# A change to a kernel

A Trainium2 kernel in raw Bass. Each change is traced through the code before it is run; then its result is given, and at the end why.

## The inputs

From the reference program:

~~~python
kernel_name = 'mk_audio_tower_d2_tok_audfeat1024_r4_a8d014'
~~~

The reference program's inputs, by name, type and shape:

~~~text
x: float32 [64, 32, 125]
L0_tok_W: float32 [256, 512]
L0_attn_W_qkv: float32 [256, 4096]
L0_attn_W_out: float32 [2048, 256]
L0_ffn_router_w: float32 [256, 8]
L0_ffn_w1: float32 [8, 256, 704]
L0_ffn_v1: float32 [8, 256, 704]
L0_ffn_w2: float32 [8, 704, 256]
L0_ffn_bias: float32 [256]
L1_attn_w_attn: float32 [256, 768]
L1_attn_b_attn: float32 [768]
L1_attn_la_attn: float32 [256, 16]
L1_attn_lb_attn: float32 [16, 768]
L1_attn_w_proj: float32 [256, 256]
L1_attn_b_proj: float32 [256]
L1_attn_la_proj: float32 [256, 16]
L1_attn_lb_proj: float32 [16, 256]
L1_attn_kv_scale: float32 []
L1_attn_kv_zero_point: float32 []
L1_ffn_W1: float32 [1024, 256]
L1_ffn_b1: float32 [1024]
L1_ffn_W2: float32 [256, 1024]
L1_ffn_b2: float32 [256]
~~~

## The kernel

This version passes the check below. Parts that the changes do not touch are left out, as marked.

~~~python
from contextlib import ExitStack
import concourse.bass as bass
from concourse import mybir
F32 = mybir.dt.float32
BF16 = mybir.dt.bfloat16
I32 = mybir.dt.int32
U32 = mybir.dt.uint32
ALU = mybir.AluOpType
ACT = mybir.ActivationFunctionType
AX = mybir.AxisListType
RMAX = bass.bass_isa.ReduceOp.max
P = 128
B, S, D = 64, 15, 256
T = B * S
NC = 2
TC = T // NC
GRP = 4 * S
NG = T // GRP
GC = NG // NC
GP = 64
NT = T // 120
DK = D // P
KT_TOK = 512 // P
NPAIR = 8
HD0 = 64
NE, F = 8, 704
WE_COLS = DK * 2 * F + 6 * D
W2_AT = DK * 2 * F
EPS = 1e-5
MAGIC = 1.5 * 2.0 ** 23
TOPK = 2
NH1, HD1 = 16, 16
NU = NT // 2
LORA, LORA_SCALE = 16, 2.0
H1 = 1024
HM = H1 // P
NSLOT = (TOPK * T) // P + NE - 1
FH = F // 2
TT = 120
LOGITS_LESS, CHOSEN = 2, 12
def build(nc, a, out, stop=9):
    ctx = ExitStack()
    with ctx:
        def sb(name, shape, dt=F32):
            return ctx.enter_context(nc.sbuf_tensor(name, shape, dt))
        def sem(name):
            return ctx.enter_context(nc.semaphore(name))
        ps = ctx.enter_context(nc.psum_tensor("ps", [P, 8, 512], F32))
# ... lines 49 to 52 left out
        ident = sb("ident", [P, P])
        mean_w = sb("mean_w", [P, P])
        eps = sb("eps", [P, 1])
        rstd = sb("rstd", [TT, NC, 4])
# ... lines 57 to 59 left out
        def cut(n0, n):
            return arena[:, n0:n0 + n]
        QT_AT, KT_AT, PT_AT, V_AT, OT_AT, S_AT = 0, 1920, 2880, 3840, 5888, 7808
        MASK_AT, WQKV_AT, WOUT_AT = 9856, 10816, 11840
# ... lines 64 to 78 left out
        hs = nc.dram_tensor("hs", (T, D), F32, kind="Internal").ap()
        ys = nc.dram_tensor("ys", (TOPK * T + NSLOT * P, D), F32, kind="Internal").ap()
# ... lines 81 to 89 left out
        def small(n0, n, rows=TT):
            return arena[0:rows, 6528 + n0:6528 + n0 + n]
# ... lines 92 to 117 left out
        ROUTE_COLS = TT + 2 * NE * NE + NSLOT + TOPK * NT + P
        route_const = cut(7808, ROUTE_COLS)[0:TT]
        dump_row = cut(7808 + ROUTE_COLS, NSLOT)
        before = route_const[:, 0:TT]
# ... lines 122 to 136 left out
        def lay(n0, n):
            return wide[:, n0:n0 + n]
# ... lines 139 to 151 left out
        w_down_q = lay(33280, 1024).bitcast(BF16).rearrange("p (k n) -> p k n", k=HM)
        stat1 = cut(3840, 384).rearrange("p (u s n) -> p u s n", u=NU, s=3)
        b_q = lay(34304, 2)
        q_stat = lay(34496, 64)
# ... lines 156 to 182 left out
        turned_to_slots, rows_in_set, rows_out_set, experts_set = (
            sem("turned_to_slots"), sem("rows_in_set"), sem("rows_out_set"), sem("experts_set"))
# ... lines 185 to 192 left out
        late_zeroed = sem("late_zeroed")
        proj1_done, qk1_copied, k1_step, k1_set = (
            sem("proj1_done"), sem("qk1_copied"), sem("k1_step"), sem("k1_set"))
        v1_done, v1_biased, v1_step, v1_copied = sem("v1_done"), sem("v1_biased"), sem("v1_step"), sem("v1_copied")
        inv_set = sem("inv_set")
        s1_done, s1_masked, s1_max, s1_less = sem("s1_done"), sem("s1_masked"), sem("s1_max"), sem("s1_less")
        s1_less_pool, prob1_last = sem("s1_less_pool"), sem("prob1_last")
        exp1_done, sum1_done, rec1_done, prob1_set = sem("exp1_done"), sem("sum1_done"), sem("rec1_done"), sem("prob1_set")
        t1_done, pt1_copied, pv1_done, ot1_copied = sem("t1_done"), sem("pt1_copied"), sem("pv1_done"), sem("ot1_copied")
# ... lines 202 to 209 left out
        def less1(u):
            return (s1_less_pool, u) if u in (1, 2) else (s1_less, 1 if u == 0 else 2)
        def bank(b, n=TC):
            return ps[:, b, 0:n]
        def ln_pe(pe, l, c, wait_h):
            wait_h(pe, c)
            if l == 0 and c == 0:
                pe.wait_ge(ones_set, 3)
            for k in range(DK):
                mm = pe.matmul(bank(4 + c), mean_w[:, :], h[:, k, c * TC:(c + 1) * TC],
                               start=(k == 0), stop=(k == DK - 1))
            mm.then_inc(ln_mean, 1)
        def ln_pe_var(pe, l, c):
            pe.wait_ge(ln_sq_set, 2 * l + c + 1)
            for t in range(4):
                for k in range(DK):
                    mm = pe.matmul(ps[0:TT, 6 + c, t:t + 1], ln_sq[:, c, k, t * TT:(t + 1) * TT], mean_w[:, 0:1],
                                   start=(k == 0), stop=(k == DK - 1))
            mm.then_inc(ln_var, 1)
        def ln_pe_spread(pe, l, c):
            if l == 0 and c == 0:
                pe.wait_ge(ident_in, 16)
            pe.wait_ge(ln_rs_set, 2 * l + c + 1)
            for t in range(4):
                mm = pe.matmul(ps[:, 6 + c, t * TT:(t + 1) * TT], rstd[:, c, t:t + 1].broadcast_to([TT, P]),
                               ident[0:TT, 0:TT], start=True, stop=True)
            mm.then_inc(ln_spread, 1)
        def ln_dve_center(dve, l, c, wait_h):
            wait_h(dve, c)
            dve.wait_ge(ln_mean, 2 * l + c + 1)
            dve.tensor_tensor(ln_xc[:, c, :, :], h[:, :, c * TC:(c + 1) * TC],
                              bank(4 + c).unsqueeze(1).broadcast_to([P, DK, TC]), ALU.subtract).then_inc(ln_xc_set, 1)
        def ln_dve_invert(dve, l, c):
            dve.wait_ge(ln_sd_set, 2 * l + c + 1)
            dve.reciprocal(rstd[:, c, :], rstd[:, c, :]).then_inc(ln_rs_set, 1)
        def ln_dve_scale(dve, l, c):
            dve.wait_ge(ln_spread, 2 * l + c + 1)
            if l == 0 and c == 0:
                dve.wait_ge(hn_zeroed, 1)
            for k in range(DK):
                norm_out = (hn_dense[:, k, c * TC:(c + 1) * TC].rearrange("p (g t) -> p g t", g=GC) if l % 2
                            else hn[:, k, c * GC:(c + 1) * GC, 0:GRP])
                i = dve.tensor_tensor(norm_out,
                                      ln_xc[:, c, k, :].rearrange("p (g t) -> p g t", g=GC),
                                      bank(6 + c).rearrange("p (g t) -> p g t", g=GC), ALU.mult)
            i.then_inc(hn_set, 1)
        def ln_act_square(act, l, c):
            act.wait_ge(ln_xc_set, 2 * l + c + 1)
            act.activation(ln_sq[:, c, :, :], ln_xc[:, c, :, :], ACT.Square).then_inc(ln_sq_set, 1)
        def ln_act_sqrt(act, l, c):
            act.wait_ge(ln_var, 2 * l + c + 1)
            act.activation(rstd[:, c, :], ps[0:TT, 6 + c, 0:4], ACT.Sqrt, bias=eps[0:TT, 0:1]).then_inc(ln_sd_set, 1)
        def added(n, m):
            return DK * NC + DK * n + m + 1
        def h_after_tok(eng, c):
            eng.wait_ge(h_added, DK * (c + 1))
        def h_after_att0(eng, c):
            eng.wait_ge(h_added, added(2 * (NPAIR - 1) + c, DK - 1))
        def h_after_moe(eng, c):
            eng.wait_ge(h_moe, DK * (c + 1))
        def h_after_att1(eng, c):
            eng.wait_ge(h_att1, DK * (c + 1))
        tables = iter(range(12))
        def load_table(act, function):
            n = next(tables)
            act.activation(probe[:, n:n + 1], eps[0:1, :], function)
# ... lines 276 to 289 left out
            def next_out_weights(i):
                sp.wait_ge(wo_done, 4 * i)
                sp.dma_start(w_out, a["w_out"][i]).then_inc(wout_in, 16)
            def next_weights(i):
                sp.wait_ge(qk_done, 6 * i)
                sp.dma_start(w_qkv, a["w_qkv"][i]).then_inc(wqkv_in, 16)
# ... lines 296 to 332 left out
        def _(pe):
# ... lines 334 to 346 left out
            def project_qk(i, c, first, banks):
                if c == 0:
                    pe.wait_ge(wqkv_in, 16 * i + 16)
                for n in range(3):
                    if not (first and c == 0 and n < 2):
                        if c == 0 or n == 2:
                            pe.wait_ge(qk_copied, 6 * i + 3 * c + n - 1)
                        else:
                            pe.wait_ge(v_copied[n], i + 1)
                    col = (n + 2) % 3 * P
# ... lines 357 to 360 left out
            def scores(i, c, first):
                pe.wait_ge(qk_copied, 6 * i + 3 * c + 3)
                for b in range(2):
                    if not (first and c == 0):
                        pe.wait_ge(s_masked, 4 * i + 2 * c - 1 + b)
                    for g in range(4):
                        mm = pe.matmul(ps[0:2 * GRP, 2 + b, g * 120:(g + 1) * 120],
                                       qT[:, c * GC + 4 * b + g, :, :].rearrange("p h q -> p (h q)"),
                                       kB[:, 4 * b + g, :, :].rearrange("p r k -> p (r k)"), start=True, stop=True)
                    mm.then_inc(s_done, 1)
            def values(i):
                for vb in range(2):
                    pe.wait_ge(qk_copied, 6 * i + 2 + vb)
                    for t in range(4):
                        for k in range(DK):
                            mm = pe.matmul(ps[:, 1 - vb, t * P:(t + 1) * P],
                                           hn[:, k, 8 * vb + 2 * t:8 * vb + 2 * t + 2, :],
                                           w_qkv[:, k, 3 * P:4 * P], start=(k == 0), stop=(k == DK - 1))
                    mm.then_inc(v_done, 1)
            def turn_probs(n, c, first=False):
                pe.wait_ge(prob_set, n + 1)
                for b in range(2):
                    if not first:
                        pe.wait_ge(pt_copied, 2 * n - 1 + b)
                        pe.wait_ge(h_added, added(n - 2, b))
                    for g in range(4):
                        mm = pe.transpose(ps[:, 4 + b, g * 120:(g + 1) * 120],
                                          sc[0:120, c, 4 * b + g, :, :], ident[0:120, 0:120])
                    mm.then_inc(t_done, 1)
            def weigh_values(i, n, c, first=False):
                pe.wait_ge(v_copied[c], i + 1)
                for b in range(2):
                    pe.wait_ge(pt_copied, 2 * n + b + 1)
                    if not first:
                        pe.wait_ge(ot_copied, 2 * n - 1 + b)
                    for g in range(4):
                        mm = pe.matmul(ps[:, 6 + b, g * 120:(g + 1) * 120], vB[:, c * GC + 4 * b + g, :],
                                       pT[:, 4 * b + g, :], start=True, stop=True)
                    mm.then_inc(pv_done, 1)
            def project_out(i, n, c, last=False):
                pe.wait_ge(ot_copied, 2 * n + 2)
                if c == 0:
                    pe.wait_ge(wout_in, 16 * i + 16)
                for m in range(DK):
                    if last:
                        pe.wait_ge(qk_copied, 6 * NPAIR)
                    else:
                        pe.wait_ge(pt_copied, 2 * n + 3 + m)
                    for k in range(2):
                        mm = pe.matmul(bank(m if last else 4 + m), w_out[:, k, m * P:(m + 1) * P],
                                       oT[:, k, c * TC:(c + 1) * TC], start=(k == 0), stop=(k == 1))
                    mm.then_inc(wo_done, 1)
            def pair(i, first=False):
                if first:
                    pe.wait_ge(hn_set, 1)
# ... lines 416 to 418 left out
                scores(i, 0, first)
                if not first:
                    project_out(i - 1, 2 * i - 2, 0)
                    weigh_values(i - 1, 2 * i - 1, 1)
                else:
                    pe.wait_ge(hn_set, 2)
                values(i)
                project_qk(i, 1, first, [1, 0, 1])
                turn_probs(2 * i, 0, first)
                scores(i, 1, first)
                if not first:
                    project_out(i - 1, 2 * i - 1, 1)
                weigh_values(i, 2 * i, 0, first)
            pair(0, first=True)
            with pe.Fori(1, NPAIR) as i:
                pair(i)
            turn_probs(2 * NPAIR - 1, 1)
            project_out(NPAIR - 1, 2 * NPAIR - 2, 0)
            weigh_values(NPAIR - 1, 2 * NPAIR - 1, 1)
            project_out(NPAIR - 1, 2 * NPAIR - 1, 1, last=True)
            for c in range(NC):
                ln_pe(pe, 1, c, h_after_att0)
            for c in range(NC):
                ln_pe_var(pe, 1, c)
                ln_pe_spread(pe, 1, c)
            pe.wait_ge(route_in, 32)
            for c in range(NC):
                pe.wait_ge(hn_set, 2 + c + 1)
                for t in range(4 * c, 4 * c + 4):
                    for k in range(DK):
                        mm = pe.matmul(ps[0:TT, 4, t * NE:(t + 1) * NE], hn_dense[:, k, t * TT:(t + 1) * TT],
                                       router[:, k, :], start=(k == 0), stop=(k == DK - 1))
                mm.then_inc(logits_done, 1)
            for t in range(NT):
                for k in range(DK):
                    mm = pe.transpose(ps[0:TT, t // 2, (t % 2) * D + k * P:(t % 2) * D + (k + 1) * P],
                                      hn_dense[:, k, t * TT:(t + 1) * TT], ident[:, :])
                if t % 2:
                    mm.then_inc(rows_turned, 1)
            pe.wait_ge(route_step, CHOSEN)
            pos = ps[0:TT, 5, 0:(NT + 1) * NE].rearrange("p (t e) -> p t e", e=NE)
            pe.matmul(pos, ones[:, :], chosen[:, NT, :].unsqueeze(1).broadcast_to([TT, NT + 1, NE]),
                      start=True, stop=False, skip_group_check=True)
            for t in range(NT):
                pe.matmul(pos[:, t + 1:NT + 1, :], ones[:, :],
                          chosen[:, t, :].unsqueeze(1).broadcast_to([TT, NT - t, NE]),
                          start=False, stop=False, skip_group_check=True)
            mm = pe.matmul(pos, before, chosen, start=False, stop=True, skip_group_check=True)
            mm.then_inc(count_done, 1)
            for i in range(TOPK * NT):
                if i % NT == 0:
                    pe.wait_ge(hot_set, i // NT + 1)
                mm = pe.matmul(ps[:, 6, 0:2 * NSLOT], row_hot[0:TT, i, :],
                               tile_hot[0:TT, i, :, :].rearrange("p w s -> p (w s)"),
                               start=(i == 0), stop=(i == TOPK * NT - 1))
            mm.then_inc(turned_to_slots, 1)
            def turn_rows(u, b):
                pe.wait_ge(x_loaded[b], 16 * u + 16)
                for k in range(DK):
                    mm = pe.transpose(ps[:, 7, k * P:(k + 1) * P], x_in_sb[:, b, k * P:(k + 1) * P], ident[:, :])
                mm.then_inc(x_turned, 1)
            def up(t, b, e, banks):
                for j in banks:
                    for k in range(DK):
                        mm = pe.matmul(bank(j, FH), x_T[:, b, k, :],
                                       experts[:, e, k * 2 * F + j * FH:k * 2 * F + (j + 1) * FH],
                                       start=(k == 0), stop=(k == DK - 1))
                    mm.then_inc(up_done, 1)
            def expert_at(t):
                return pe.value_load(expert_of[0:1, bass.ds(t, 1)], min_val=0, max_val=NE - 1)
            def turn_hidden(t, b, first=False):
                pe.wait_ge(hid_set, 2 * t + 2)
                if not first:
                    pe.wait_ge(hidT_a, t)
                    pe.wait_ge(hidT_b, t)
                for f in range(6):
                    n = min(P, F - f * P)
                    mm = pe.transpose(ps[0:n, 4 + f // 4, (f % 4) * P:(f % 4 + 1) * P],
                                      hid[:, b, f * P:f * P + n], ident[:, :])
                    if f in (3, 5):
                        mm.then_inc(hid_turned, 1)
            def down(t, b, first=False):
                e = expert_at(t)
                pe.wait_ge(hidT_a, t + 1)
                pe.wait_ge(hidT_b, t + 1)
                if first:
                    pe.wait_ge(rows_out_set, 1)
                else:
                    pe.wait_ge(y_copied, t)
                for f in range(6):
                    n = min(P, F - f * P)
                    mm = pe.matmul(bank(6, D), hid_T[0:n, b, f, :],
                                   experts[0:n, e, W2_AT + f * D:W2_AT + (f + 1) * D], start=(f == 0), stop=(f == 5))
                mm.then_inc(down_done, 1)
            def expert_tile(u, b, at=2):
                t = 2 * u + b
                e = expert_at(t)
                pe.wait_ge(x_copied, t + 1)
                if at > 0:
                    pe.wait_ge(gelu_done, 2 * t)
                up(t, b, e, (0, 1))
                if at > 0:
                    turn_hidden(t - 1, 1 - b, at == 1)
                up(t, b, e, (2, 3))
                if at != 3:
                    turn_rows(u + b, 1 - b)
                if at > 0:
                    down(t - 1, 1 - b, at == 1)
            pe.wait_ge(experts_set, 1)
            turn_rows(0, 0)
            expert_tile(0, 0, at=0)
            expert_tile(0, 1, at=1)
            with pe.Fori(1, NSLOT // 2 - 1) as u:
                expert_tile(u, 0)
                expert_tile(u, 1)
            expert_tile(NSLOT // 2 - 1, 0)
            expert_tile(NSLOT // 2 - 1, 1, at=3)
            turn_hidden(NSLOT - 1, 1)
            down(NSLOT - 1, 1)
            pe.wait_ge(att1_in, 48)
            for k in range(DK):
                for n in range(2):
                    pe.matmul(ps[:, 2 * k + n, 0:384], lora_att_a[:, k * P:(k + 1) * P],
                              lora_att_b[:, n * 384:(n + 1) * 384], start=True, stop=True)
                mm = pe.matmul(bank(4 + k, D), lora_proj_a[:, k * P:(k + 1) * P], lora_proj_b, start=True, stop=True)
            mm.then_inc(lora_done, 1)
            pe.wait_ge(lora_added, 1)
            for t in range(NT):
                pe.wait_ge(y_mixed, t + 1)
                for m in range(DK):
                    mm = pe.transpose(ps[:, 2 * (t // 4) + m, (t % 4) * TT:(t % 4 + 1) * TT],
                                      y_got[0:TT, 0, t, m * P:(m + 1) * P], ident[0:TT, 0:TT])
                mm.then_inc(y_turned, 1)
            for c in range(NC):
                ln_pe(pe, 2, c, h_after_moe)
            for c in range(NC):
                ln_pe_var(pe, 2, c)
                ln_pe_spread(pe, 2, c)
            def project_qk1(c):
                pe.wait_ge(hn_set, 4 + c + 1)
                for n in range(4):
                    if c == 1 and n >= 2:
                        pe.wait_ge(qk1_copied, 4 + n - 1)
                    for k in range(DK):
                        mm = pe.matmul(bank(n if c == 0 else 5 + 2 * (n % 2)), w_att[:, k, n * P:(n + 1) * P],
                                       hn[:, k, c * GC:(c + 1) * GC, 0:GRP], start=(k == 0), stop=(k == DK - 1))
                    mm.then_inc(proj1_done, 1)
            def values1(c):
                pe.wait_ge(hn_set, 4 + c + 1)
                for t in range(4 * c, 4 * c + 4):
                    if c == 1 and t % 2 == 0:
                        pe.wait_ge(v1_biased, t // 2 - 1)
                    for k in range(DK):
                        mm = pe.matmul(ps[:, 4 + 2 * (t // 2 % 2), (t % 2) * D:(t % 2 + 1) * D],
                                       hn[:, k, 2 * t:2 * t + 2, :], w_att[:, k, 2 * D:3 * D],
                                       start=(k == 0), stop=(k == DK - 1))
                    if t % 2:
                        mm.then_inc(v1_done, 1)
            def scores1(u):
                if u == 0:
                    pe.wait_ge(qk1_copied, 4)
                    pe.wait_ge(lay_zeroed, 3)
                pe.wait_ge(k1_set, u // 2 + 1)
                if u > 0:
                    pe.wait_ge(s1_masked, u)
                for n in range(8):
                    al, f, half = n // 4, n // 2 % 2, n % 2
                    g = 4 * u + 2 * al + half
                    for j in range(4):
                        at = (al * 2 + f) * 2 * GRP
                        mm = pe.matmul(ps[64 * half:64 * half + 64, j, at:at + 2 * GRP].rearrange("p (r k) -> p r k", r=2),
                                       q1[32 * j:32 * j + 32, f, g, :],
                                       k1[32 * j:32 * j + 32, :, f, g * GRP:(g + 1) * GRP], start=True, stop=True)
                mm.then_inc(s1_done, 1)
            def attend1(u):
                if u < NU - 1:
                    pe.wait_ge(prob1_set, u + 1)
                else:
                    pe.wait_ge(prob1_last, 1)
                for n in range(4):
                    if u == 0 and n < 2:
                        pe.wait_ge(v1_biased, 4)
                        pe.wait_ge(qk1_copied, 8)
                    else:
                        pe.wait_ge(pt1_copied, 4 * u + n - 1)
                    for i in range(4):
                        mm = pe.transpose(ps[:, 4 + n % 2, i * P:(i + 1) * P], sc1[u // 2][:, u % 2, i, n, :, :], ident[:, :])
                    mm.then_inc(t1_done, 1)
                pe.wait_ge(v1_copied, min(2, u // 2 + 1))
                pe.wait_ge(pt1_copied, 4 * u + 4)
                if u > 1:
                    pe.wait_ge(ot1_copied, u - 1)
                for f in range(DK):
                    for g in range(4):
                        for j in range(4):
                            mm = pe.matmul(ps[32 * j:32 * j + 32, 6 + u % 2, (4 * f + g) * GRP:(4 * f + g + 1) * GRP],
                                           v1B[:, 4 * u + g, 4 * f + j, :],
                                           pT1[:, u % 2, g // 2, 4 * f + j, (g % 2) * GP:(g % 2) * GP + GRP],
                                           start=True, stop=True)
                mm.then_inc(pv1_done, 1)
            def keep_warm(pe, n):
                if n:
                    pe.wait_ge(qk1_copied, 8)
                for _ in range(n):
                    pe.matmul(bank(7, P), mean_w[:, :], mean_w[:, :], start=True, stop=True)
            project_qk1(0)
            values1(0)
            scores1(0)
            project_qk1(1)
            scores1(1)
            values1(1)
            scores1(2)
            keep_warm(pe, 6)
            scores1(3)
            attend1(0)
            attend1(1)
            keep_warm(pe, 0)
            attend1(2)
            keep_warm(pe, 0)
            attend1(3)
            for c in range(NC):
                pe.wait_ge(ot1_copied, 2 * c + 2)
                if c == 0:
                    pe.wait_ge(s1_masked, NU)
                for m in range(DK):
                    for k in range(DK):
                        mm = pe.matmul(bank(2 * c + m), w_proj[:, k, m * P:(m + 1) * P], oT1[:, k, c * TC:(c + 1) * TC],
                                       start=(k == 0), stop=(k == DK - 1))
                    mm.then_inc(out1_done, 1)
            for c in range(NC):
                ln_pe(pe, 3, c, h_after_att1)
            for c in range(NC):
                ln_pe_var(pe, 3, c)
                ln_pe_spread(pe, 3, c)
            pe.wait_ge(w_q_set, 2)
            for n in range(NC * HM):
                c, m = n // HM, n % HM
                if m == 0:
                    pe.wait_ge(x_q_set, c + 1)
                if n >= 8:
                    pe.wait_ge(hid1_set, n - 7)
                for k in range(DK):
                    mm = pe.matmul(bank(n % 8), w_up_q[:, k, m * P:(m + 1) * P], x_q[:, k, c * TC:(c + 1) * TC],
                                   start=(k == 0), stop=(k == DK - 1))
                mm.then_inc(up1_done, 1)
            pe.wait_ge(hid1_set, HM * NC)
            for k in range(HM):
                pe.wait_ge(hid_q_set, k + 1)
                for c in range(NC):
                    for m in range(DK):
                        mm = pe.matmul(bank(2 * c + m), w_down_q[:, k, m * P:(m + 1) * P],
                                       hid_q[:, k, c * TC:(c + 1) * TC], start=(k == 0), stop=(k == HM - 1))
                        if k == HM - 1:
                            mm.then_inc(down1_done, 1)
        @block.scalar
        def _(act):
            act.wait_ge(ones_set, 3)
            load_table(act, ACT.Sqrt)
            for c in range(NC):
                ln_act_square(act, 0, c)
            for c in range(NC):
                ln_act_sqrt(act, 0, c)
            load_table(act, ACT.Exp)
            def copy_qk(i, c, first, banks):
                for n in range(3):
                    act.wait_ge(qk_done, 6 * i + 3 * c + n + 1)
                    if n == 0:
                        if first and c == 0:
                            act.wait_ge(keys_zeroed, 1)
                        else:
                            act.wait_ge(s_done, 4 * i + 2 * c)
                        for r in range(2):
                            ins = act.activation(kB[HD0 * r:HD0 * (r + 1), :, r, :],
                                                 ps[HD0 * r:HD0 * (r + 1), banks[n], 0:TC]
                                                 .rearrange("p (g k) -> p g k", g=GC), ACT.Copy)
                        ins.then_inc(qk_copied, 1)
                    else:
                        act.activation(qT[:, c * GC:(c + 1) * GC, n - 1, :],
                                       bank(banks[n]).rearrange("p (g q) -> p g q", g=GC), ACT.Copy,
                                       scale=HD0 ** -0.5).then_inc(qk_copied, 1)
            def copy_probs(n, first=False):
                for b in range(2):
                    act.wait_ge(t_done, 2 * n + b + 1)
                    if not first and b == 0:
                        act.wait_ge(pv_done, 2 * n)
                    act.activation(pT[:, 4 * b:4 * b + 4, :], bank(4 + b), ACT.Copy).then_inc(pt_copied, 1)
            def exps(i, c):
                act.wait_ge(s_less, 2 * i + c + 1)
                act.activation(sc[0:120, c, :, :, 0:GRP], sc[0:120, c, :, :, 0:GRP], ACT.Exp).then_inc(exp_done, 1)
            def copy_values(i, first):
                act.wait_ge(v_done, 2 * i + 1)
                if first:
                    act.wait_ge(blocks_zeroed, 1)
                else:
                    act.wait_ge(pv_done, 4 * i - 2)
                for half in range(2):
                    for r in range(2):
                        ins = act.activation(
                            vB[64 * r:64 * r + 64, half:8:2, 64 * r:64 * r + 64],
                            ps[64 * half:64 * half + 64, 1, 0:512].rearrange("p (t r d) -> p t r d", t=4, r=2)[:, :, r, :],
                            ACT.Copy)
                ins.then_inc(v_copied[0], 1)
            def copy_out(n, c):
                for b in range(2):
                    act.wait_ge(pv_done, 2 * n + b + 1)
                    t0 = c * TC + b * 4 * GRP
                    act.activation(oT[:, :, t0:t0 + 4 * GRP].rearrange("p h (g q) -> p g h q", g=4),
                                   bank(6 + b).rearrange("p (g h q) -> p g h q", g=4, h=2),
                                   ACT.Copy).then_inc(ot_copied, 1)
            def pair(i, first=False):
                copy_qk(i, 0, first, [0, 1, 0])
                if not first:
                    copy_probs(2 * i - 1)
                exps(i, 0)
                if not first:
                    copy_out(2 * i - 1, 1)
                copy_values(i, first)
                copy_qk(i, 1, first, [1, 0, 1])
                copy_probs(2 * i, first)
                exps(i, 1)
                copy_out(2 * i, 0)
            pair(0, first=True)
            with act.Fori(1, NPAIR) as i:
                pair(i)
            copy_probs(2 * NPAIR - 1)
            load_table(act, ACT.Sqrt)
            copy_out(2 * NPAIR - 1, 1)
            for c in range(NC):
                ln_act_square(act, 1, c)
            for c in range(NC):
                ln_act_sqrt(act, 1, c)
            load_table(act, ACT.Exp)
            act.wait_ge(route_step, LOGITS_LESS)
            act.activation(prob, prob, ACT.Exp).then_inc(route_exp, 1)
            load_table(act, ACT.Gelu)
            for n in range(NT // 2):
                act.wait_ge(rows_turned, n + 1)
                act.activation(hn_rows[0:TT, 2 * n:2 * n + 2, :], ps[0:TT, n, :], ACT.Copy).then_inc(rows_copied, 1)
            def copy_x(t, b):
                act.wait_ge(x_turned, t + 1)
                act.activation(x_T[:, b, :, :], bank(7, D), ACT.Copy).then_inc(x_copied, 1)
            def expert_tile(t, b, at=2):
                for j in range(2):
                    act.wait_ge(up_done, 4 * t + j + 1)
                    act.activation(hid[:, b, j * FH:(j + 1) * FH], bank(j, FH), ACT.Gelu).then_inc(gelu_done, 1)
                if at > 0:
                    copy_hidden(t - 1, 1 - b)
                if at != 3:
                    copy_x(t + 1, 1 - b)
            def copy_hidden(t, b):
                act.wait_ge(hid_turned, 2 * t + 1)
                act.activation(hid_T[:, b, 0:4, :], ps[:, 4, :], ACT.Copy).then_inc(hidT_a, 1)
            copy_x(0, 0)
            expert_tile(0, 0, at=0)
            expert_tile(1, 1, at=1)
            with act.Fori(1, NSLOT // 2 - 1) as u:
                expert_tile(2 * u, 0)
                expert_tile(2 * u + 1, 1)
            expert_tile(NSLOT - 2, 0)
            expert_tile(NSLOT - 1, 1, at=3)
            copy_hidden(NSLOT - 1, 1)
            load_table(act, ACT.Sqrt)
            for c in range(NC):
                ln_act_square(act, 2, c)
            for c in range(NC):
                ln_act_sqrt(act, 2, c)
            def copy_qk1(c):
                for n in range(4):
                    act.wait_ge(proj1_done, 4 * c + n + 1)
                    src = bank(n if c == 0 else 5 + 2 * (n % 2)).rearrange("p (g t) -> p g t", g=GC)
                    if n < 2:
                        act.activation(q1[:, n, c * GC:(c + 1) * GC, 0:GRP], src, ACT.Identity,
                                       bias=b_q[:, n:n + 1], scale=HD1 ** -0.5).then_inc(qk1_copied, 1)
                    else:
                        act.activation(kq[:, c, n - 2, :].rearrange("p (g t) -> p g t", g=GC), src, ACT.Identity,
                                       bias=b_qk[:, n:n + 1]).then_inc(qk1_copied, 1)
            def part_keys1(c):
                act.wait_ge(k1_step, 4 * c + 4)
                for r in range(2):
                    i = act.activation(k1[:, r, :, c * TC:(c + 1) * TC], kq[:, c, :, :], ACT.Copy,
                                       scale=parity[:, r:r + 1])
                i.then_inc(k1_set, 1)
            def copy_values1(c):
                act.wait_ge(v1_step, 4 * c + 4)
                act.wait_ge(lay_zeroed, 3)
                for half in range(2):
                    for r in range(2):
                        i = act.activation(
                            v1B[64 * r:64 * r + 64, GC * c + half:GC * (c + 1):2, :, HD1 * r:HD1 * (r + 1)],
                            v1[64 * half:64 * half + 64, 4 * c:4 * c + 4, :]
                            .rearrange("p t (n r d) -> p t n r d", r=2, d=HD1)[:, :, :, r, :], ACT.Copy)
                i.then_inc(v1_copied, 1)
            def exps1(u):
                act.wait_ge(*less1(u))
                part = sc1_rows[u // 2][:, u % 2, :, 0:GRP]
                act.activation(part, part, ACT.Exp).then_inc(exp1_done, 1)
            def copy_probs1(u):
                for n in range(4):
                    act.wait_ge(t1_done, 4 * u + n + 1)
                    act.activation(pT1[:, u % 2, n // 2, 4 * (n % 2):4 * (n % 2) + 4, :], ps[:, 4 + n % 2, :],
                                   ACT.Copy).then_inc(pt1_copied, 1)
            def copy_out1(u):
                act.wait_ge(pv1_done, u + 1)
                act.activation(oT1[:, :, u * 4 * GRP:(u + 1) * 4 * GRP], bank(6 + u % 2), ACT.Copy).then_inc(ot1_copied, 1)
            def copies1(u):
                copy_probs1(u)
                copy_out1(u)
            act.wait_ge(inv_set, 2)
            copy_qk1(0)
            part_keys1(0)
            copy_values1(0)
            load_table(act, ACT.Exp)
            copy_qk1(1)
            exps1(0)
            part_keys1(1)
            exps1(1)
            exps1(2)
            copies1(0)
            copy_probs1(1)
# ... lines 838 to 864 left out
        def _(dve):
            dve.memset(mean_w[:, :], 1.0 / D).then_inc(ones_set, 1)
            dve.memset(eps[:, :], EPS).then_inc(ones_set, 1)
            dve.memset(hn[:, :, :, GRP:GP], 0.0).then_inc(hn_zeroed, 1)
# ... lines 869 to 881 left out
            def rows(c):
                return sc[0:120, c, :, :, 0:GRP].rearrange("p g r k -> p (g r) k")
            def stat(c, n):
                return stat0[0:120, c, n, :].unsqueeze(2).broadcast_to([120, 2 * GC, GRP])
            def mask_and_max(i, c, first):
                n = 2 * i + c
                if first:
                    dve.wait_ge(mask0_in, 16)
                    dve.wait_ge(blocks_zeroed, 2)
                else:
                    dve.wait_ge(t_done, 2 * n - 2)
                for b in range(2):
# ... lines 894 to 902 left out
            def sums(i, c):
                n = 2 * i + c
                dve.wait_ge(exp_done, n + 1)
                dve.tensor_reduce(stat0[0:120, c, 1, :], rows(c), AX.X, ALU.add).then_inc(sum_done, 1)
                dve.wait_ge(sum_done, n + 1)
                dve.reciprocal(stat0[0:120, c, 2, :], stat0[0:120, c, 1, :]).then_inc(rec_done, 1)
            def copy_values(i, first):
                dve.wait_ge(v_done, 2 * i + 2)
                if first:
                    dve.wait_ge(blocks_zeroed, 1)
                else:
                    dve.wait_ge(pv_done, 4 * i)
                for half in range(2):
                    for r in range(2):
                        ins = dve.tensor_copy(
                            vB[64 * r:64 * r + 64, 8 + half:16:2, 64 * r:64 * r + 64],
                            ps[64 * half:64 * half + 64, 0, 0:512].rearrange("p (t r d) -> p t r d", t=4, r=2)[:, :, r, :])
                ins.then_inc(v_copied[1], 1)
            def add_out(i, c, last=False):
                n = 2 * i + c
                for m in range(DK):
                    dve.wait_ge(wo_done, 2 * n + m + 1)
                    part = h[:, m, c * TC:(c + 1) * TC]
                    dve.tensor_tensor(part, bank(m if last else 4 + m), part, ALU.add).then_inc(h_added, 1)
            def pair(i, first=False):
                mask_and_max(i, 0, first)
                if not first:
                    add_out(i - 1, 0)
                sums(i, 0)
                copy_values(i, first)
                mask_and_max(i, 1, first)
                if not first:
                    add_out(i - 1, 1)
                sums(i, 1)
            pair(0, first=True)
            with dve.Fori(1, NPAIR) as i:
                pair(i)
            add_out(NPAIR - 1, 0)
            add_out(NPAIR - 1, 1, last=True)
            for c in range(NC):
                ln_dve_center(dve, 1, c, h_after_att0)
# ... lines 944 to 947 left out
            def step(ins):
                nonlocal steps
                steps += 1
                ins.then_inc(route_step, 1)
                dve.wait_ge(route_step, steps)
            def over(x, axis, shape):
                return x.unsqueeze(axis).broadcast_to(shape)
# ... lines 955 to 1014 left out
            def add_moe(c):
                dve.wait_ge(y_turned, 4 * c + 4)
                for m in range(DK):
                    part = h[:, m, c * TC:(c + 1) * TC]
                    dve.scalar_tensor_tensor(part, bank(2 * c + m), moe_bias[:, m:m + 1], part,
                                             ALU.add, ALU.add).then_inc(h_moe, 1)
            def gate_values(t, b):
                for j in range(2):
                    dve.wait_ge(gelu_done, 2 * t + j + 1)
                    dve.wait_ge(up_done, 4 * t + j + 3)
                    part = hid[:, b, j * FH:(j + 1) * FH]
                    dve.tensor_tensor(part, bank(2 + j, FH), part, ALU.mult).then_inc(hid_set, 1)
            def copy_turned(t, b):
                dve.wait_ge(hid_turned, 2 * t + 2)
                dve.tensor_copy(hid_T[:, b, 4, :], ps[:, 5, 0:P])
                dve.tensor_copy(hid_T[0:F - 5 * P, b, 5, :], ps[0:F - 5 * P, 5, P:2 * P]).then_inc(hidT_b, 1)
            def copy_y(u, b, first=False):
                dve.wait_ge(down_done, 2 * u + b + 1)
                if not first:
                    dve.wait_ge(y_stored[b], 16 * u)
                dve.tensor_scalar(y_sb[:, b, :], bank(6, D), slot_gate[:, bass.ds(2 * u + b, 1)], None, ALU.mult)\
                    .then_inc(y_copied, 1)
            def expert_tile(u, b, first=False):
                copy_turned(2 * u + b - 1, 1 - b)
                gate_values(2 * u + b, b)
                copy_y(u + b - 1, 1 - b, first)
            gate_values(0, 0)
            expert_tile(0, 1, first=True)
            expert_tile(1, 0, first=True)
            expert_tile(1, 1)
            with dve.Fori(2, NSLOT // 2) as u:
# ... lines 1046 to 1074 left out
            for w, wide_w in enumerate((w_up, w_down)):
                dve.tensor_reduce(q_stat[:, w:w + 1], wide_w, AX.X, ALU.max, apply_absolute_value=True).then_inc(w_max, 1)
            def to_levels(x, steps, n):
                for s1, s2, op0, op1 in ((inv_scale, kv_zero, ALU.mult, ALU.add), (0.0, 255.0, ALU.max, ALU.min),
                                         (MAGIC, MAGIC, ALU.add, ALU.subtract),
                                         (kv_zero, kv_scale, ALU.subtract, ALU.mult)):
                    dve.tensor_scalar(x, x, s1, s2, op0, op1).then_inc(steps, 1)
                    n += 1
                    dve.wait_ge(steps, n)
            def bias_values1(c):
                for n in range(2):
                    dve.wait_ge(v1_done, 2 * c + n + 1)
                    dve.tensor_tensor(v1[:, 4 * c + 2 * n:4 * c + 2 * n + 2, :],
                                      ps[:, 4 + 2 * n, :].rearrange("p (t n) -> p t n", t=2),
                                      b_v.unsqueeze(1).broadcast_to([P, 2, D]), ALU.add).then_inc(v1_biased, 1)
            def keys1(c):
                dve.wait_ge(qk1_copied, 4 * c + 4)
                to_levels(kq[:, c, :, :], k1_step, 4 * c)
            def values1(c):
                dve.wait_ge(v1_biased, 2 * c + 2)
                to_levels(v1[:, 4 * c:4 * c + 4, :], v1_step, 4 * c)
            def rows1(u):
                return sc1_rows[u // 2][:, u % 2, :, 0:GRP]
            def stats1(u, n):
                return stat1[:, u, n, :].unsqueeze(2).broadcast_to([P, 2 * NH1, GRP])
            def mask_and_max1(u):
# ... lines 1101 to 1105 left out
                for j in range(4):
                    i = dve.tensor_tensor(
                        sc1_rows[u // 2][:, u % 2, 8 * j:8 * j + 8, 0:GRP],
                        bank(j).rearrange("p (n k) -> p n k", n=8),
                        mask1.unsqueeze(1).broadcast_to([P, 8, GRP]), ALU.add)
                i.then_inc(s1_masked, 1)
                dve.wait_ge(s1_masked, u + 1)
                dve.tensor_reduce(stat1[:, u, 0, :], rows1(u), AX.X, ALU.max).then_inc(s1_max, 1)
                if u not in (1, 2):
                    dve.wait_ge(s1_max, u + 1)
                    dve.tensor_tensor(rows1(u), rows1(u), stats1(u, 0), ALU.subtract).then_inc(s1_less, 1)
            def sums1(u):
                dve.wait_ge(exp1_done, u + 1)
                dve.tensor_reduce(stat1[:, u, 1, :], rows1(u), AX.X, ALU.add).then_inc(sum1_done, 1)
                dve.wait_ge(sum1_done, u + 1)
                dve.reciprocal(stat1[:, u, 2, :], stat1[:, u, 1, :]).then_inc(rec1_done, 1)
# ... lines 1122 to 1136 left out
            sums1(3)
            dve.wait_ge(rec1_done, NU)
            dve.tensor_tensor(rows1(NU - 1), rows1(NU - 1), stats1(NU - 1, 2), ALU.mult).then_inc(prob1_last, 1)
            dve.wait_ge(w_all, 1)
            dve.tensor_scalar(q_stat[:, 4:6], q_stat[:, 2:4], 1.0 / 127.0, 1e-8, ALU.mult, ALU.max).then_inc(w_step, 1)
# ... lines 1142 to 1157 left out
            for c in range(NC):
# ... lines 1159 to 1162 left out
                dve.tensor_reduce(q_stat[:, 12 + c:13 + c], part, AX.XY, ALU.max).then_inc(x_range, 1)
                dve.tensor_reduce(q_stat[:, 14 + c:15 + c], part, AX.XY, ALU.min, negate=True).then_inc(x_range, 1)
            def levels(at, all_reduced, step_sem, n):
                dve.wait_ge(all_reduced, 1)
                def col(i):
                    return q_stat[:, at + i:at + i + 1]
                def then(ins):
                    nonlocal n
                    n += 1
                    ins.then_inc(step_sem, 1)
                    dve.wait_ge(step_sem, n)
# ... lines 1174 to 1193 left out
            for n in range(HM):
# ... lines 1195 to 1197 left out
                dve.tensor_reduce(q_stat[:, 32 + n:33 + n], part, AX.XY, ALU.max)
                i = dve.tensor_reduce(q_stat[:, 40 + n:41 + n], part, AX.XY, ALU.min, negate=True)
            i.then_inc(hid_range, 1)
            dve.wait_ge(hid_range, 1)
# ... lines 1202 to 1231 left out
            def normalise(i, c):
                n = 2 * i + c
                pool.wait_ge(rec_done, n + 1)
                part = sc[0:120, c, :, :, 0:GRP].rearrange("p g r k -> p (g r) k")
                pool.tensor_tensor(part, part, stat0[0:120, c, 2, :].unsqueeze(2).broadcast_to([120, 2 * GC, GRP]),
                                   ALU.mult).then_inc(prob_set, 1)
# ... lines 1238 to 1240 left out
            def load_rows(t):
                pool.indirect_dma_start(
                    out=x_in_sb[:, t % 2, :], out_offset=None, in_=hs,
                    in_offset=bass.IndirectOffsetOnAxis(ap=row_in[:, t:t + 1], axis=0)).then_inc(x_loaded[t % 2], 16)
            def store_rows(t):
                pool.wait_ge(y_copied, t + 1)
                pool.indirect_dma_start(
                    out=ys, out_offset=bass.IndirectOffsetOnAxis(ap=row_out[:, t:t + 1], axis=0),
                    in_=y_sb[:, t % 2, :], in_offset=None).then_inc(y_stored[t % 2], 16)
# ... lines 1250 to 1268 left out
            def normalise1(u):
                pool.wait_ge(rec1_done, u + 1)
                part = sc1_rows[u // 2][:, u % 2, :, 0:GRP]
                pool.tensor_tensor(part, part, stat1[:, u, 2, :].unsqueeze(2).broadcast_to([P, 2 * NH1, GRP]),
                                   ALU.mult).then_inc(prob1_set, 1)
            def subtract_max1(u):
                pool.wait_ge(s1_max, u + 1)
                part = sc1_rows[u // 2][:, u % 2, :, 0:GRP]
                pool.tensor_tensor(part, part, stat1[:, u, 0, :].unsqueeze(2).broadcast_to([P, 2 * NH1, GRP]),
                                   ALU.subtract).then_inc(s1_less_pool, 1)
# ... lines 1279 to 1292 left out
def position_table():
    import numpy as np
    pos = np.arange(S, dtype=np.float32)[:, None]
    div = np.exp(np.arange(0, D, 2, dtype=np.float32) * np.float32(-(np.log(10000.0) / D)))
    pe = np.zeros((S, D), dtype=np.float32)
    pe[:, 0::2] = np.sin(pos * div)
    pe[:, 1::2] = np.cos(pos * div)
    return pe
def layer0_mask():
    import numpy as np
    slopes = (np.float64(2.0) ** (-2.0 ** -2.0)) ** np.arange(1, 33, dtype=np.float32)
    slopes = slopes.astype(np.float32)
    b, t = np.divmod(np.arange(GRP), S)
    seen = (b[:, None] == b[None, :]) & (t[:, None] >= t[None, :])
    rel = (t[None, :] - t[:, None]).astype(np.float32)
    m = np.empty((2, GRP, 16, GRP), np.float32)
    for hq in range(2):
        for kv in range(16):
            m[hq, :, kv, :] = np.where(seen, slopes[2 * kv + hq] * rel, np.float32(-1e30))
    return m.reshape(120, 8, 2, GRP)
def layer1_masks():
    import numpy as np
    b, t = np.divmod(np.arange(GRP), S)
    seen = (b[:, None] == b[None, :]) & (t[:, None] >= t[None, :])
    m = np.zeros((2, GP, GRP), np.float32)
    m[:, 0:GRP, :] = np.where(seen, np.float32(0), np.float32(-1e30))
    odd = (np.arange(P) // HD1) % 2
    return np.concatenate([np.stack([1 - odd, odd], axis=1).astype(np.float32), m.reshape(P, GRP)], axis=1)
def kernel(**inputs):
# ... lines 1322 to 1352 left out
    arrays["route_const"] = np.concatenate([
        (r120[:, None] < r120[None, :]).astype(np.float32), np.tile(row, (TT, 1)),
        (1 + TT * np.arange(TOPK * NT)[None, :] + r120[:, None]).astype(np.float32),
        np.tile(np.arange(P, dtype=np.float32), (TT, 1))], axis=1)
# ... lines 1357 to 1369 left out
    arrays["experts"] = np.concatenate([np.concatenate([w1, v1], axis=3).reshape(NE, P, DK * 2 * F),
                                        w2.reshape(NE, P, 6 * D)], axis=2)
    nc = bacc.Bacc("TRN2", target_bir_lowering=False, num_devices=1)
    sent, aps = {}, {}
    for name, x in arrays.items():
        x = np.ascontiguousarray(x)
        sent[name + "_dram"] = x
        aps[name] = nc.dram_tensor(name + "_dram", x.shape, mybir.dt.from_np(x.dtype), kind="ExternalInput").ap()
    out = nc.dram_tensor("out_dram", (P, DK, T), F32, kind="ExternalOutput").ap()
# ... lines 1379 to 1383 left out
~~~

## The check

Each version is built for the chip and then run in the instruction-level simulator with its race detector on. The run must end, and the outputs must be finite and agree with the reference within bounds. A version can fail by a data race, a semaphore race, a deadlock, NaN or inf, wrong values, a read of memory that it has not written, or a refusal by the build. The simulator fills memory that was never written with NaN and refuses most reads of bytes that still belong to an earlier tile.

## Change 1, to the kernel above

~~~diff
--- before.py
+++ after.py
@@ -616,11 +616,11 @@
                                            pT1[:, u % 2, g // 2, 4 * f + j, (g % 2) * GP:(g % 2) * GP + GRP],
                                            start=True, stop=True)
                 mm.then_inc(pv1_done, 1)
-            def keep_warm(pe, n):
-                if n:
-                    pe.wait_ge(qk1_copied, 8)
+            def keep_warm(pe, n, late=False):
+                if late:
+                    pe.wait_ge(s1_masked, NU)
                 for _ in range(n):
-                    pe.matmul(bank(7, P), mean_w[:, :], mean_w[:, :], start=True, stop=True)
+                    pe.matmul(bank(0 if late else 7, P), mean_w[:, :], mean_w[:, :], start=True, stop=True)
             project_qk1(0)
             values1(0)
             scores1(0)
@@ -628,13 +628,14 @@
             scores1(1)
             values1(1)
             scores1(2)
-            keep_warm(pe, 6)
+            pe.wait_ge(qk1_copied, 8)
+            keep_warm(pe, 8)
             scores1(3)
             attend1(0)
             attend1(1)
-            keep_warm(pe, 0)
+            keep_warm(pe, 16, late=True)
             attend1(2)
-            keep_warm(pe, 0)
+            keep_warm(pe, 6, late=True)
             attend1(3)
             for c in range(NC):
                 pe.wait_ge(ot1_copied, 2 * c + 2)
~~~

### Trace

1. The diff, hunk by hunk.
 - `keep_warm` gains `late=False`. Its inner `qk1_copied` wait is removed, a wait `s1_masked >= NU` applies when late, and the target is `bank(0, P)` when late or `bank(7, P)` otherwise.
 - After `scores1(2)`: an explicit `pe.wait_ge(qk1_copied, 8)`, then 8 filler matmuls to bank 7 in place of 6.
 - After `attend1(1)`: 0 fillers become 16 late ones on bank 0.
 - After `attend1(2)`: 0 fillers become 6 late ones on bank 0.
 - No increment is added. The only SBUF read is `mean_w`.

2. Constants. T = 64*15 = 960, NT = 8, NU = 4, TC = 480. The late wait is therefore `s1_masked >= 4`. The semaphore is incremented once per `mask_and_max1(u)`, on the j = 3 add, which suits `pe.wait_ge(s1_masked, u)` for u = 1, 2, 3. The existing `pe.wait_ge(s1_masked, NU)` before the output projection uses the same final value, 4.

3. Early fillers on bank 7: does removing the inner wait expose a reader? Within this phase bank 7 is written by `project_qk1(1)` for n = 1 and n = 3, through `5 + 2 * (n % 2)`. ScalarE reads it in `copy_qk1(1)`, and n = 3 there is the eighth `qk1_copied` increment. The wait is now issued by the caller directly before `keep_warm(pe, 8)`, with the same engine and value. `values1(1)` writes `4 + 2 * (t // 2 % 2)`, that is banks 4 and 6, so DVE's `bias_values1` does not read bank 7. Closed by `pe.wait_ge(qk1_copied, 8)`.

4. Can that wait block for ever? ScalarE runs `copy_qk1(0)`, `part_keys1(0)`, `copy_values1(0)`, then `copy_qk1(1)`, which needs `proj1_done` up to 8. `project_qk1(1)` has been issued by then. The point of the wait in the PE stream is where it was before, since the old call had n = 6 and took the branch. Two more matmuls follow it, without semaphores. Closed.

5. Bank 7 afterwards. `attend1(1)` writes `6 + u % 2` = 7 with `start=True` for each block. The Trainium skill's page on TensorE says matmuls complete in program order, so the filler data is overwritten before `pv1_done` reaches 2. Columns: the filler fills 0..127, and attend writes 8 blocks of 60, columns 0..479, on four 32-partition groups. `copy_out1(1)` reads `bank(7)` with 480 columns, all written by attend. No filler value reaches a reader.

6. Could the different row/column tile shapes of filler and attend matter? The attend matmuls have a K of 128 and outputs at partitions 32j, while the filler is full size. Both span all row groups, so they are not writes from different row tiles to one bank. On bank 0 the predecessor differs: `scores1(3)` uses K = 32 row tiles at partitions 32j, with tile j writing bank j. Could a full-array filler into bank 0 overlap the last tile write there? Between them stands the `s1_masked >= 4` wait, which requires DVE to have read bank 0 after `s1_done` reached 4. Those writes have ended. Closed.

7. Late fillers on bank 0: who reads it? After `scores1(3)`, DVE reads `bank(j)` for j = 0..3 in `mask_and_max1(3)`. The j = 0 read precedes the j = 3 instruction that carries the increment. Does the increment cover the j = 0 read? VectorE is strict FIFO by the Trainium skill, and it is the j = 3 completion that increments. The later `tensor_reduce` reads `rows1(u)` in SBUF. So once the count is 4, no printed reader of bank 0 remains from the scores. The wait is inside `if late:` and precedes the loop.

8. Do other engines use bank 0 during attend1(2) and attend1(3)? ScalarE's `copy_probs1` reads `ps[:, 4 + n % 2, :]`, banks 4 and 5. `copy_out1` reads 6 and 7. Its bank 0 read in `copy_qk1(0)` is the first of those copies, long past once `qk1_copied` has reached 8. Pool has no PSUM operand in its printed lines. DVE's printed lines there, `sums1`, the `prob1_last` multiply and the `q_stat` work, name SBUF only. The DVE sequence between `sums1` and `sums1(3)` is left out, so any other PSUM use there is not visible.

9. Deadlock question: `s1_masked >= 4` is now demanded before `attend1(2)`. Does `mask_and_max1(3)` need attend1(2) or later?
 - PE: `scores1(3)` is issued before `attend1(0)`. It needs `k1_set >= 2` and `s1_masked >= 3`, and the third mask needs no PE work after `scores1(2)`.
 - DVE: the visible body adds into `sc1_rows[1][:, 1]` and `stat1[:, 3]`. Attend1(2) reads `sc1[1][:, 0]`, another half, so no reuse of the slot forces a wait on attend1(2).
 - The head of `mask_and_max1` and its place in the DVE order are left out.

10. If DVE puts `sums1(0)`, `sums1(1)` or `sums1(2)` before the last mask, does a cycle arise? Those wait for `exp1_done` 1, 2 and 3. ScalarE issues `exps1(0)`, `exps1(1)` and `exps1(2)` all before `copies1(0)`. They need `s1_less` 1 and `s1_less_pool` 1 and 2, which come from the maxima of u = 0, 1, 2. None needs attend1(2). `sums1(3)` itself needs the masked rows of u = 3, so it must follow that mask. No cycle in the printed lines.

11. Second late call, after `attend1(2)`: the count is already 4 and never drops, so the wait passes. Six matmuls write bank 0 again, columns 0..127. No reader stands between them and the projection.

12. Output projection, c = 0, m = 0: `bank(2 * c + m)` = bank 0, k = 0 with `start=True`, 480 columns. In has_written terms the first matmul clears the bank's bits and overwrites the filler; k = 1 then adds. Is an accumulation group open in bank 0 while fillers clear bits? The score matmuls each have `start=True, stop=True`, and the projection group opens only after the last filler. The projection groups use separate banks 0, 1, 2, 3. Closed.

13. Operands. `mean_w` is F32 [128, 128], memset by DVE at the start, and the early fillers and `ln_pe` read it in the same form. It is its own `sb` tensor, not a cut of the arena, and `ln_pe(pe, 3, ...)` still needs it. K = 128, M = 128, N = 128 fp32 stays within one 2 KiB bank. `bank(0 if late else 7, P)` resolves at build time. Space is unchanged.

14. Semaphore races: the new waits use monotonic semaphores with one incrementing engine each, at their final value in this phase (8 and 4). The `s1_masked` wait before the projection becomes redundant but is kept.

15. Weighing. No fault was found. The riskiest new access is the first late filler writing bank 0 after DVE's read of the last scores; `pe.wait_ge(s1_masked, NU)` closes it. The remaining doubt is the hidden DVE order around `mask_and_max1(3)`. The forecast is a pass.

Verdict before the run: it passes the check (chance of passing: 93 in 100).

### Result

The version passed the check.

## Why change 1 passed

A near version failed with a data race:

~~~text
PsumBankConflict: PSUM bank conflict (core 0): Activation READ(ps) and the earlier PE WRITE(ps) both use PSUM bank 7, partitions 0-31, and nothing orders them: the earlier instruction is PE instruction #1607 and engine Activation is only synchronized with PE instructions through #1598.
Prior Instruction I-1847 :  PE Matmult out=[dt.float32@ps_set+3584:[[4096, 128], [1, 128]]] in=[dt.float32@mean_w_set:[[128, 128], [1, 128]], dt.float32@mean_w_set:[[128, 128], [1, 128]]] start_tensor_calc=True stop_tensor_calc=True tile_size=(128, 128) tile_position=(0, 0) 
[cut]
~~~

From that version to this one:

~~~diff
--- before.py
+++ after.py
@@ -617,9 +617,9 @@
                                            start=True, stop=True)
                 mm.then_inc(pv1_done, 1)
-            def keep_warm(pe, n):
-                if n:
-                    pe.wait_ge(qk1_copied, 8)
+            def keep_warm(pe, n, late=False):
+                if late:
+                    pe.wait_ge(s1_masked, NU)
                 for _ in range(n):
-                    pe.matmul(bank(7, P), mean_w[:, :], mean_w[:, :], start=True, stop=True)
+                    pe.matmul(bank(0 if late else 7, P), mean_w[:, :], mean_w[:, :], start=True, stop=True)
             project_qk1(0)
             values1(0)
@@ -629,11 +629,12 @@
             values1(1)
             scores1(2)
-            keep_warm(pe, 6)
+            pe.wait_ge(qk1_copied, 8)
+            keep_warm(pe, 8)
             scores1(3)
             attend1(0)
             attend1(1)
-            keep_warm(pe, 16)
+            keep_warm(pe, 16, late=True)
             attend1(2)
-            keep_warm(pe, 0)
+            keep_warm(pe, 6, late=True)
             attend1(3)
             for c in range(NC):
~~~

PE issues 22 late fillers (16 after `attend1(1)`, 6 after `attend1(2)`). They are safe only in a bank that no other engine is still reading. They go to `bank(0 if late else 7, P)`, behind `pe.wait_ge(s1_masked, NU)`. Bank 0 held the last scores. Its last printed reader is the j = 0 add of `mask_and_max1(3)`, and the j = 3 add after it on the same DVE queue brings the count to 4. Bank 0 is next used by the output projection on PE itself, whose k = 0 matmul has `start=True` and overwrites the filler.

The near version kept bank 7: `keep_warm(pe, 16)` waited only for `qk1_copied >= 8`, which had long been met. `attend1(1)` writes bank `6 + u % 2` = 7, and `copy_out1(1)` reads it after `pv1_done >= 2`. That count covers the attend matmuls and no filler behind them. The message names an Activation READ of bank 7 and an earlier PE write from `mean_w`, with Activation synchronised only through #1598 and the write at #1607. The reader is likely `copy_out1(1)`.

The deciding rule, that two engines on one bank and partitions need an order, comes from the message. The Trainium skill's PSUM page adds that such overlap raises `PSUM_COLLISION`. The early fillers may keep bank 7: `pe.wait_ge(qk1_copied, 8)` puts them after ScalarE's reads, and `attend1(1)` overwrites them before `pv1_done` reaches 2.

The trace in hindsight. The forecast was right. Steps 7 and 8 decided it: bank 0's last score reader is covered by the count of 4, and ScalarE's late reads are in banks 4 to 7. Steps 3 and 5 closed the early fillers in bank 7. Steps 8, 9 and 10 rested partly on left-out lines: the head of `mask_and_max1` and the DVE order before `sums1(3)`. The pass settles in the simulator that this order makes no deadlock and that no hidden bank 0 access conflicts. The trace did not ask what late fillers in bank 7 would have met, `copy_out1(1)`, which is the reason for the move. The pass settles nothing about the chip.

To carry over. When filler matmuls are added on PE between real ones, find the last reader of the target PSUM bank on every other engine, and check that a wait ahead of the filler covers that read; a semaphore from the real matmuls does not cover fillers issued after them.
